# A change to a kernel

A Trainium2 kernel in raw Bass. Each change is traced through the code before it is run; then its result is given, and at the end why.

## The inputs

From the reference program:

~~~python
kernel_name = 'mk_adaln_d2_jaxref_r8_1b7aad'
~~~

The reference program's inputs, by name, type and shape:

~~~text
L0_attn_x: float32 [2, 1024, 128]
L0_attn_Wq: float32 [128, 128]
L0_attn_Wk: float32 [128, 128]
L0_attn_Wv: float32 [128, 128]
L0_ffn_cn_w1: float32 [128, 128]
L0_ffn_cn_b1: float32 [128]
L0_ffn_cn_w2: float32 [128, 64]
L0_ffn_cn_b2: float32 [64]
L0_ffn_cn_w3: float32 [64, 32]
L0_ffn_cn_b3: float32 [32]
L0_ffn_cn_w4: float32 [32, 1]
L0_ffn_cn_b4: float32 [1]
L0_ffn_gc_w1: float32 [128, 64]
L0_ffn_gc_b1: float32 [64]
L0_ffn_gc_w2: float32 [64, 32]
L0_ffn_gc_b2: float32 [32]
L0_ffn_gc_w3: float32 [32, 1]
L0_ffn_gc_b3: float32 [1]
L0_ffn_adaptive_range: float32 [1]
L0_c: float32 [2, 128]
L0_wmod: float32 [128, 768]
L1_attn_norm_w: float32 [2, 128]
L1_attn_in_proj_w: float32 [2, 512, 128]
L1_attn_conv_w: float32 [2, 256, 4]
L1_attn_conv_b: float32 [2, 256]
L1_attn_x_proj_w: float32 [2, 40, 256]
L1_attn_dt_w: float32 [2, 256, 8]
L1_attn_dt_b: float32 [2, 256]
L1_attn_A_log: float32 [2, 256, 16]
L1_attn_Dp: float32 [2, 256]
L1_attn_out_w: float32 [2, 128, 256]
L1_ffn_ln_gamma: float32 [128]
L1_ffn_ln_beta: float32 [128]
L1_ffn_router_w: float32 [128, 8]
L1_ffn_gate_up_w: float32 [8, 128, 1024]
L1_ffn_down_w: float32 [8, 512, 128]
L1_ffn_shared_gate_up_w: float32 [128, 256]
L1_ffn_shared_down_w: float32 [128, 128]
L1_c: float32 [2, 128]
L1_wmod: float32 [128, 768]
~~~

## The kernel

This version passes the check below. Parts that the changes do not touch are left out, as marked.

~~~python
from contextlib import ExitStack
import numpy as np
import concourse.bass as bass
from concourse import mybir
# ... lines 5 to 10 stand in the diff
P = 128
NB = 2
S = 1024
D = 128
TOK = NB * S
NT = TOK // P
TB = S // P
CH = 512
NC = TOK // CH
H, HD = 16, 8
BH = NB * H
DI, DS, DTR, KW = 256, 16, 8, 4
NBLK = DI // P
# ... lines 24 to 29 stand in the diff
NCK = 1 + (S - P) // STEP
assert P + (NCK - 1) * STEP == S
EPS = 1e-5
BETA = 0.6
CPL_COLS = ("cn_b1", "cn_b2", "cn_b3", "cn_w4", "cn_b4", "gc_b1", "gc_b2", "gc_w3", "gc_b3", "adaptive_range")
class Sig:
    def __init__(self, nc, ctx, name):
        self.sem = ctx.enter_context(nc.semaphore(name))
        self.n = 0
    def up(self, by=1):
        self.n += by
        return self.sem, by
    def at(self):
        return self.sem, self.n
class Ring:
    def __init__(self, nc, ctx):
        self.full = [ctx.enter_context(nc.semaphore(f"bank_full{k}")) for k in range(8)]
        self.free = [ctx.enter_context(nc.semaphore(f"bank_free{k}")) for k in range(8)]
        self.used = [0] * 8
        self.tiles, self.first, self.turn = [], 0, 0
    def bind(self, tiles, first=0):
        self.tiles, self.first, self.turn = tiles, first, 0
    def take(self):
        i = self.turn % len(self.tiles)
        self.turn += 1
        k = self.first + i
        use = self.used[k]
        self.used[k] += 1
        return Bank(self.tiles[i], (self.free[k], use), (self.full[k], use + 1), (self.free[k], use + 1))
class Bank:
    def __init__(self, ps, open_, full, left):
        self.ps, self.open, self.full, self.left = ps, open_, full, left
def wait_from(engine, sem, n):
    if n > 0:
        engine.wait_ge(sem, n)
def build(nc, A, out):
    ctx = ExitStack()
    with ctx:
        K = Kernel(nc, ctx, A, out)
# ... lines 69 to 74 left out
class Kernel:
    def __init__(self, nc, ctx, A, out):
        self.nc, self.ctx, self.A, self.out = nc, ctx, A, out
        self.pe, self.ve, self.ac, self.po, self.sp = nc.tensor, nc.vector, nc.scalar, nc.gpsimd, nc.sync
        self.ring = Ring(nc, ctx)
    def sb(self, scope, name, shape, dt=F32):
        return scope.enter_context(self.nc.sbuf_tensor(name, shape, dt))
    def banks(self, scope, name, n, first=0, wide=1):
        shape = [P, CH] if wide == 1 else [P, wide, CH]
        return [scope.enter_context(self.nc.psum_tensor(f"{name}{k}", shape, F32)) for k in range(n)]
    def sig(self, name):
        return Sig(self.nc, self.ctx, name)
# ... lines 87 to 93 left out
    def constants(self):
        A, ctx, pe, ve, ac, po, sp = self.A, self.ctx, self.pe, self.ve, self.ac, self.po, self.sp
        sb = lambda n, s, d=F32: self.sb(ctx, n, s, d)
        self.X = sb("x", [P, NT, D])
        self.HT = sb("h_t", [P, TOK])
        self.N = sb("normed", [P, NT, D])
        self.ident = sb("ident", [P, P])
        self.identb = sb("identb", [P, P], BF16)
        self.half = sb("minus_half", [P, NT])
# ... lines 103 to 111 left out
        self.mrow = [sb(f"mod_row{l}", [P, NB, 6, D]) for l in range(2)]
# ... lines 113 to 115 left out
        self.in_k = self.sig("in_ident")
        self.in_w = self.sig("in_weights")
# ... lines 118 to 121 left out
        self.ln_stats, self.ln_aggr, self.ln_eps, self.ln_root, self.normed = (
            self.sig(n) for n in ("ln_stats", "ln_aggr", "ln_eps", "ln_root", "normed"))
        self.mod_v, self.mod_g = self.sig("mod_vector"), self.sig("mod_gpsimd")
        for l in range(2):
            ac.dma_start(self.cT[l][:], A[f"cT{l}"]).then_inc(*self.in_c[l].up(16))
            ac.dma_start(self.wmod[l][:], A[f"L{l}_wmod"]).then_inc(*self.in_c[l].up(16))
        for b in range(NB):
            sp.dma_start(self.X[:, b * TB:(b + 1) * TB, :],
                         A["L0_attn_x"][b].rearrange("(k p) d -> p k d", p=P)).then_inc(*self.in_x[b].up(16))
        sp.dma_start(self.ident[:], A["k_ident"]).then_inc(*self.in_k.up(16))
        po.memset(self.half[:], -0.5).then_inc(*self.const_set.up())
        self.half_set = self.const_set.at()
        ac.wait_ge(*self.in_k.at())
        ac.activation(self.identb[:], self.ident[:], ACT.Copy).then_inc(*self.identb_set.up())
    def ac_silu_c(self, l):
        self.ac.wait_ge(*self.in_c[l].at())
        self.ac.activation(self.sil[l][:], self.cT[l][:], ACT.Silu).then_inc(*self.silu_c.up())
    def pe_mod_cols(self, l):
        pe, bank = self.pe, self.ring.take()
# ... lines 141 to 149 left out
        ve, m, step = self.ve, self.mcol[l], self.col_step
# ... lines 151 to 171 left out
        pe, ve, ac = self.pe, self.ve, self.ac
# ... lines 173 to 193 left out
    def po_finish_rows(self, l, rows_in):
        po, step, n = self.po, self.gate_rows, NB * D
        row = lambda i: self.mrow[l][:, :, i, :]
# ... lines 197 to 204 left out
        po = self.po
# ... lines 206 to 211 left out
    def layer_norm(self, src, ready):
        ve = self.ve
        def ve_stats(b):
            for m in ready[b]:
                ve.wait_ge(*m)
            tiles = range(b * TB, (b + 1) * TB)
# ... lines 218 to 234 left out
    def turn(self, normed, scale, bias, extra=(), to=None):
        pe, ve, ac = self.pe, self.ve, self.ac
        def pe_turn(c, bank):
            wait_from(pe, *bank.open)
            for j in range(4):
                pe.wait_ge(*normed[4 * c + j])
                mm = pe.transpose(bank.ps[:, j * P:(j + 1) * P], self.N[:, 4 * c + j, :], self.ident[:])
            mm.then_inc(bank.full[0], 1)
        def ac_turn(c, bank, dst):
            for m in extra:
                ac.wait_ge(*m)
            ac.wait_ge(*bank.full)
            ac.activation(dst, bank.ps[:], ACT.Identity, scale=scale(c // 2),
                          bias=bias(c // 2) if bias else 0.0).then_inc(bank.left[0], 1)
        def ve_turn(c, bank, dst):
            for m in extra:
                ve.wait_ge(*m)
            ve.wait_ge(*bank.full)
            if bias:
                ve.tensor_scalar(dst, bank.ps[:], scale(c // 2), bias(c // 2), ALU.mult, ALU.add).then_inc(
                    bank.left[0], 1)
            else:
                ve.tensor_scalar(dst, bank.ps[:], scale(c // 2), None, ALU.mult).then_inc(bank.left[0], 1)
        done = []
        pe.wait_ge(*self.in_k.at())
        for c in range(NC):
            bank = self.ring.take()
            pe_turn(c, bank)
            (ac_turn, ve_turn)[c % 2](c, bank, to(c) if to else self.HT[:, c * CH:(c + 1) * CH])
            done.append(bank.left)
        return done
    PARTS = ((0, TB), (TB, 3 * TB // 2), (3 * TB // 2, NT))
    def add_gated(self, src, l, i, ready):
        ve, po = self.ve, self.po
        def gated(engine, step, lo, hi, marks):
            b, n = lo // TB, hi - lo
            for m in marks:
                engine.wait_ge(*m)
            row = self.mrow[l][:, b, i:i + 1, :].to_broadcast([P, n, D])
            engine.tensor_tensor(src[:, lo:hi, :], src[:, lo:hi, :], row, ALU.mult).then_inc(*step.up())
            engine.wait_ge(*step.at())
            engine.tensor_tensor(self.X[:, lo:hi, :], self.X[:, lo:hi, :], src[:, lo:hi, :], ALU.add).then_inc(
                *step.up())
            return step.at()
        done = []
        for k, (lo, hi) in enumerate(self.PARTS):
            done.append(gated(po, self.mod_g, lo, hi, ready[k]) if k == 2 else gated(ve, self.mod_v, lo, hi, ready[k]))
        return done
    def mod_rows(self, dst, src, l, shift, normed):
        ve, po = self.ve, self.po
        def shifted(engine, step, lo, hi):
            b, n = lo // TB, hi - lo
            row = lambda i: self.mrow[l][:, b, i:i + 1, :].to_broadcast([P, n, D])
# ... lines 288 to 294 left out
        for k, (lo, hi) in enumerate(self.PARTS):
            done.append(shifted(po, self.mod_g, lo, hi) if k == 2 else shifted(ve, self.mod_v, lo, hi))
        return done
    def attention(self):
        nc, A, pe, ve, ac, po, sp = self.nc, self.A, self.pe, self.ve, self.ac, self.po, self.sp
        with ExitStack() as scope:
# ... lines 301 to 343 left out
            SC = float(HD) ** -0.5
# ... lines 345 to 615 left out
        A, pe, ve, ac, sp = self.A, self.pe, self.ve, self.ac, self.sp
# ... lines 617 to 797 left out
    def mamba(self):
        nc, A, pe, ve, ac, po, sp = self.nc, self.A, self.pe, self.ve, self.ac, self.po, self.sp
        with ExitStack() as scope:
# ... lines 801 to 885 left out
            for l in range(NL):
                with ExitStack() as pre:
                    self.ring.bind(self.banks(pre, f"m{l}_ps", 4))
                    wide = [pre.enter_context(nc.psum_tensor(f"m{l}_wide{k}", [P, S], F32)) for k in range(2)]
# ... lines 890 to 900 left out
        ve, step = self.ve, self.tri_set
# ... lines 902 to 912 left out
        ve, ac = self.ve, self.ac
        N, ssq = self.N, self.stat[:, :, 0]
# ... lines 915 to 931 left out
    def mamba_inputs(self, l, wide, xm_ready, rms, in_w):
        pe, ve, ac, po, sp = self.pe, self.ve, self.ac, self.po, self.sp
        N, hp, xb, zs, delta, du, dr = self.N, self.hp, self.xb, self.zs, self.delta, self.du, self.dr
        iw, xw, cw, cb, dtw, nw, ring = self.iw, self.xw, self.cw, self.cb, self.dtw, self.nw, self.ring
# ... lines 936 to 942 left out
        normed = []
# ... lines 944 to 950 left out
        ht = self.turn(normed, lambda b: nw[:, l:l + 1], None, (in_w,),
                       to=lambda c: hp[:, chunk[c][0], KW - 1 + chunk[c][1]:KW - 1 + chunk[c][1] + CH])
# ... lines 953 to 958 left out
        conv, low, mids, read_low, dx = {}, {}, {}, {}, {}
# ... lines 960 to 1106 left out
        def pe_du_turn(b, c, n, bank):
# ... lines 1108 to 1110 left out
            for i in range(n):
                for blk in range(NBLK):
                    lo, to = (c + i) * STEP, i * DI + blk * P
# ... lines 1114 to 1169 left out
        def turn_time(b):
            bank = ring.take()
            pe_b_turn(b, bank)
            ready = [ve_b_turn(b, bank)]
# ... lines 1174 to 1178 left out
            banks = []
# ... lines 1180 to 1183 left out
        for c in range(NC):
# ... lines 1185 to 1187 left out
            summed = ve_taps(c, bank)
# ... lines 1189 to 1207 left out
        for engine in (pe, ac, po, ve, sp):
            for m in last:
                engine.wait_ge(*m)
    def mamba_out(self, l, last_y):
        pe, ve, ring = self.pe, self.ve, self.ring
        zs, ow = self.zs, self.ow
        def pe_out(c, bank):
# ... lines 1215 to 1217 left out
            for j in range(4):
                t = 4 * c + j
                b, off = t // TB, (t % TB) * P
# ... lines 1221 to 1236 left out
    def mamba_scan(self, l):
        nc, pe, ve, ac, po, sp = self.nc, self.pe, self.ve, self.ac, self.po, self.sp
        with ExitStack() as scope:
            vps = [scope.enter_context(nc.psum_tensor(f"v{l}_{k}", [P, S], F32)) for k in range(NBLK)]
            hps = scope.enter_context(nc.psum_tensor(f"h{l}", [P, S], F32))
            yps = scope.enter_context(nc.psum_tensor(f"y{l}", [P, S], F32))
# ... lines 1243 to 1252 left out
            def sp_c_row(b, n):
# ... lines 1254 to 1256 left out
                sp.dma_start(csb[g % 3][:], self.c_dram[l, b, n:n + 1, :].to_broadcast([P, S])).then_inc(
                    *c_in[g % 3].up(16))
            def ac_filter(b, n):
                g = state(b, n)
                wait_from(ac, vmm.sem, NBLK * (g - 2))
                for c in range(NCK):
                    lo = c * STEP + DS if c else 0
                    w = ac.activation(wf[g % 3][:, lo:c * STEP + P], tri[min(c, 1)][:], ACT.Copy,
                                      scale=self.bT[b][:, c, n:n + 1])
                w.then_inc(*wset.up())
            def ac_decay(b, n):
                for blk in range(NBLK):
                    u = NBLK * state(b, n) + blk
                    wait_from(ac, hs.sem, u - 3)
                    ac.activation(da[u % 4], delta[:, blk, b, :], ACT.Exp,
                                  scale=am[:, l, blk, n:n + 1]).then_inc(*decay.up())
# ... lines 1273 to 1278 left out
            def po_skip(b):
                wait_from(po, gated.sem, NBLK * (NB * l + b))
                po.tensor_scalar(yacc, xb[:, 1, b, :], self.dp[:, l, 1:2], None, ALU.mult).then_inc(*skip.up())
# ... lines 1282 to 1290 left out
            def ve_scan(b, n, blk):
# ... lines 1292 to 1296 left out
                ve.tensor_tensor_scan((hps[:], hh)[blk], da[u % 4], vps[blk][:], 0.0, ALU.mult, ALU.add).then_inc(*hs.up())
            def ve_output(b, n):
# ... lines 1299 to 1302 left out
                ve.tensor_tensor(yp[0], hps[:], csb[g % 3][:], ALU.mult).then_inc(*ys.up())
            def po_output(b, n):
# ... lines 1305 to 1308 left out
                po.tensor_tensor(yp[1], hh, csb[g % 3][:], ALU.mult).then_inc(*yg.up())
# ... lines 1310 to 1313 left out
                po.tensor_tensor(yacc, yacc, yp[1], ALU.add).then_inc(*added.up())
            def pe_sum(b, n):
                pe.wait_ge(ys.sem, state(b, n) + 1)
                for c in range(2):
                    mm = pe.matmul(yps[:, c * CH:(c + 1) * CH], self.ident[:], yp[0][:, c * CH:(c + 1) * CH],
                                   start=False, stop=(n == DS - 1), skip_group_check=True)
                mm.then_inc(*ysum.up())
            def ve_gate(b, blk):
                ve.wait_ge((ysum, added)[blk].sem, state(b, DS - 1) + 1)
                y = (yps[:], yacc)[blk]
                ve.tensor_tensor(zs[:, blk, b, :], zs[:, blk, b, :], y, ALU.mult).then_inc(*gated.up())
# ... lines 1325 to 1334 left out
            for g, (b, n) in enumerate(states):
# ... lines 1336 to 1354 left out
                if g + 1 < len(states):
                    pe_momentum(*states[g + 1], 1)
            for blk in range(NBLK):
                y_ready[NB - 1] = ve_gate(NB - 1, blk)
            return y_ready
    def experts(self):
        nc, A, pe, ve, ac, po, sp = self.nc, self.A, self.pe, self.ve, self.ac, self.po, self.sp
        with ExitStack() as scope:
            sb = lambda n, s, d=F32: self.sb(scope, n, s, d)
            in_w = self.in_w
            gam, bet = sb("ln_gamma", [P, 1]), sb("ln_beta", [P, 1])
            rw, iota = sb("router_w", [P, E]), sb("iota", [P, E])
            sgu, sdn = sb("shared_gate_up", [P, 2 * P]), sb("shared_down", [P, D])
# ... lines 1368 to 1573 stand in the diff
        for b in range(NB):
            for m in marks[b]:
                sp.wait_ge(*m)
            sp.dma_start(self.out[b].rearrange("(k p) d -> p k d", p=P),
                         self.X[:, b * TB:(b + 1) * TB, :]).then_inc(*stored.up(16))
        sp.wait_ge(*stored.at())
def _layout(inputs):
    f = {k: np.ascontiguousarray(v) for k, v in inputs.items()}
    a = {"L0_attn_x": f["L0_attn_x"]}
    for l in range(2):
        a[f"cT{l}"] = f[f"L{l}_c"].T
        a[f"L{l}_wmod"] = f[f"L{l}_wmod"]
    for n in "qkv":
# ... lines 1587 to 1603 left out
    a["out_wT"] = m["out_w"].transpose(2, 0, 1).reshape(NBLK, P, NL, D).transpose(1, 0, 2, 3)
# ... lines 1605 to 1607 left out
    a["gate_up_w"] = f["L1_ffn_gate_up_w"]
    a["down_w"] = f["L1_ffn_down_w"].reshape(E, FB, P, D).transpose(0, 2, 1, 3)
# ... lines 1610 to 1615 left out
    for to, frm, sign in ((0, 2, 1.0), (1, 3, -1.0), (2, 0, -1.0), (3, 1, 1.0)):
# ... lines 1617 to 1619 left out
    a["k_iota"] = np.tile(np.arange(E, dtype=np.float32), (P, 1))
# ... lines 1621 to 1632 left out
~~~

## The check

Each version is built for the chip and then run in the instruction-level simulator with its race detector on. The run must end, and the outputs must be finite and agree with the reference within bounds. A version can fail by a data race, a semaphore race, a deadlock, NaN or inf, wrong values, a read of memory that it has not written, or a refusal by the build. The simulator fills memory that was never written with NaN and refuses most reads of bytes that still belong to an earlier tile. The race detector takes semaphore waits and drains, with what follows from them, as order. Queue order serves between TensorE's matmuls and transposes, except in the row-tile case below; on another engine it does not order a compute instruction's write after an earlier compute instruction's read, whatever the distance. It also counts as data races, when nothing orders them, two engines on one PSUM bank and 32-partition quadrant, reads included; two matmuls from different row tiles of one tiling mode into one bank and quadrant; and two Pool instructions in which different Q7 cores both read or both write the same 16 partitions, the cores being counted from each operand's start partition. A wait on an engine's compute instruction covers its earlier compute instructions. Most reads of SBUF or PSUM bytes last written under another tensor's name are refused, padding included.

## Change 1, to the kernel above

~~~diff
--- before.py
+++ after.py
@@ -5,6 +5,7 @@
 F32 = mybir.dt.float32
 BF16 = mybir.dt.bfloat16
 U32 = mybir.dt.uint32
+I32 = mybir.dt.int32
 ALU = mybir.AluOpType
 ACT = mybir.ActivationFunctionType
 AX_X = mybir.AxisListType.X
@@ -24,6 +25,7 @@
 NL = 2
 E, FF = 8, 512
 FB = FF // P
+NTILE = (2 * TOK + E * (P - 1)) // P
 R2 = 2 * DS
 LOW = slice(3 * R2, 3 * R2 + DTR)
 STEP = P - DS
@@ -1368,206 +1370,415 @@
             for t, n in ((gam, "ln_gamma"), (bet, "ln_beta"), (rw, "router_w"), (iota, "k_iota"),
                          (sgu, "shared_gate_up_w"), (sdn, "shared_down_w")):
                 ac.dma_start(t[:], A[n]).then_inc(*in_w.up(16))
-            gu = [sb(f"gate_up{s}", [P, 2 * FF]) for s in range(2)]
-            dn = [sb(f"down{s}", [P, FB, D]) for s in range(2)]
+            gu_all = sb("gate_up_all", [P, E * 2 * FF])
+            dn_all = sb("down_all", [P, E * FF])
+            gu = [sb(f"gate_up{s}", [P, 2 * FF]) for s in range(3)]
+            dn = [sb(f"down{s}", [P, FF]) for s in range(3)]
             hm = sb("moe_in", [P, NT, D])
-            acc = sb("moe_out", [P, NT, D])
+            acc = sb("moe_shared", [P, NT, D])
             lg = sb("logits", [P, NT, E])
             top = sb("top_values", [P, NT, 8])
             idx = sb("top_index", [P, NT, 8], U32)
             idf = sb("top_index_f", [P, NT, 8])
-            comb = sb("combine", [P, E, NT])
-            e2, w1, w2 = sb("exp_second", [P, NT]), sb("weight1", [P, NT]), sb("weight2", [P, NT])
+            e2, wt = sb("exp_second", [P, NT]), sb("weights", [P, 2 * NT])
             mk = [sb(f"mask{i}", [P, NT, E]) for i in range(2)]
-            gc = [sb(f"gate{i}", [P, CH]) for i in range(2)]
-            sg = [sb(f"silu_gate{i}", [P, CH]) for i in range(2)]
-            act = [sb(f"hidden{i}", [P, FB, CH]) for i in range(2)]
-            got = [self.sig(f"expert_in{s}") for s in range(2)]
-            gu_mm, clip, gate, hid, dn_mm, summed = (
-                self.sig(n) for n in ("gate_up_mm", "clipped", "gate_silu", "hidden", "down_mm", "summed"))
-            sh_gate, top_step, exp2 = (self.sig(n) for n in ("shared_silu", "top_step", "exp_second_done"))
-            def sp_fetch(e, s):
-                wait_from(sp, dn_mm.sem, NC * (e - 1))
-                sp.dma_start(gu[s][:], A["gate_up_w"][e:e + 1].rearrange("a d f -> (a d) f")).then_inc(*got[s].up(16))
-                sp.dma_start(dn[s][:], A["down_w"][e:e + 1].rearrange("a p k d -> (a p) k d")).then_inc(*got[s].up(16))
-            sp_fetch(0, 0)
+            both, off = sb("mask_both", [P, NT, E]), sb("offset", [P, E, NT])
+            tot, inc, first = (sb(n, [P, E, NT]) for n in ("tile_count", "count_to", "not_first"))
+            more, nte, end, base = sb("more_tiles", [P, E, NT]), *(sb(n, [P, E]) for n in ("tiles", "tile_end", "tile_base"))
+            slot, sloti, pos = sb("slot", [P, 2 * NT]), sb("slot_i", [P, 2 * NT], I32), sb("slot_pos", [P, 2 * NT])
+            ones, before = sb("ones", [P, P]), sb("before", [P, P])
+            at_p, at_t = sb("at_pos", [P, P]), sb("at_tile", [P, NTILE])
+            code, trash = sb("code", [P, 2 * NT]), sb("trash_row", [P, NTILE])
+            A1, B1 = sb("one_hot_pos", [P, 2 * NT, P]), sb("one_hot_tile", [P, 2 * NT, 2, NTILE])
+            past, eid = sb("past", [P, NTILE, E]), sb("expert_of", [P, NTILE], I32)
+            eidf, low, high = (sb(n, [P, NTILE]) for n in ("expert_of_f", "row_low", "row_high"))
+            src, dst = sb("row_from", [P, NTILE], U32), sb("row_to", [P, NTILE], U32)
+            ws = sb("slot_weight", [P, NTILE])
+            got = A1[:].rearrange("p (i t) d -> p i t d", i=2)
+            shg, shu = hm[:].rearrange("p t d -> p (t d)"), sb("shared_up", [P, TOK])[:]
+            xg = [sb(f"tile_rows{s}", [P, D]) for s in range(3)]
+            xt = [sb(f"tile_t{s}", [P, P]) for s in range(2)]
+            gc = [sb(f"gate{s}", [P, CH]) for s in range(2)]
+            sg = [sb(f"silu_gate{s}", [P, CH]) for s in range(2)]
+            hd = [sb(f"hidden{s}", [P, CH]) for s in range(2)]
+            yo = [sb(f"tile_out{s}", [P, D]) for s in range(3)]
+            n_dram = nc.dram_tensor("moe_normed", (TOK, D), F32, kind="Internal").ap()
+            y_dram = nc.dram_tensor("moe_out_rows", (2 * TOK + NTILE * P, D), F32, kind="Internal").ap()
+            (w_in, n_put, fixed, route, exp2, sh_step, weigh, x_mm, x_out, w_copy, d_copy, up_mm, clip, gate, hid, dn_mm,
+             y_out, y_in, mixed) = (self.sig(n) for n in (
+                "experts_in", "normed_put", "route_const", "route", "exp_second_done", "shared_step", "weigh", "x_mm", "x_out",
+                "gate_up_copy", "down_copy", "gate_up_mm", "clipped", "gate_silu", "hidden", "down_mm", "y_out", "y_in",
+                "mixed"))
+            x_in = [self.sig(f"x_in{s}") for s in range(3)]
+            y_put = [self.sig(f"y_put{s}") for s in range(3)]
+            for e in range(E):
+                sp.dma_start(gu_all[:, e * 2 * FF:(e + 1) * 2 * FF],
+                             A["gate_up_w"][e:e + 1].rearrange("a d f -> (a d) f")).then_inc(*w_in.up(16))
+                sp.dma_start(dn_all[:, e * FF:(e + 1) * FF].rearrange("p (k d) -> p k d", k=FB),
+                             A["down_w"][e:e + 1].rearrange("a p k d -> (a p) k d")).then_inc(*w_in.up(16))
+            def po_constants():
+                po.iota(at_p[:], [[1, P]], base=0, channel_multiplier=0, allow_small_or_imprecise_dtypes=True).then_inc(
+                    *fixed.up())
+                po.iota(at_t[:], [[P, NTILE]], base=0, channel_multiplier=0, allow_small_or_imprecise_dtypes=True).then_inc(
+                    *fixed.up())
+                po.iota(code[:], [[P, 2 * NT]], base=1, channel_multiplier=1, allow_small_or_imprecise_dtypes=True).then_inc(
+                    *fixed.up())
+                po.iota(trash[:], [[P, NTILE]], base=2 * TOK + 1, channel_multiplier=1,
+                        allow_small_or_imprecise_dtypes=True).then_inc(*fixed.up())
+                po.memset(ones[:], 1.0).then_inc(*fixed.up())
+                po.memset(first[:], 1.0).then_inc(*fixed.up())
+                po.wait_ge(*fixed.at())
+                po.memset(first[:, :, 0:1], 0.0).then_inc(*fixed.up())
+            def ve_constants():
+                ve.wait_ge(*fixed.at())
+                ve.wait_ge(*self.in_k.at())
+                ve.tensor_tensor_scan(before[:], ones[:], self.ident[:], 0.0, ALU.mult, ALU.add).then_inc(*route.up())
+                ve.wait_ge(*route.at())
+                ve.tensor_tensor(before[:], before[:], self.ident[:], ALU.subtract).then_inc(*route.up())
+                return route.at()
+            po_constants()
             normed = self.layer_norm(self.X, [self.x_parts[0:1], self.x_parts[1:3]])
             m = self.mod_rows(hm, self.N, 1, 3, normed)
             normed = self.layer_norm(hm, [m, m])
-            with ExitStack() as pre:
-                ring = self.ring
-                ring.bind(self.banks(pre, "moe_ps", 8))
-                ac.wait_ge(*in_w.at())
-                ht = self.turn(normed, lambda b: gam[:], lambda b: bet[:], (in_w.at(),))
-                pe.wait_ge(*in_w.at())
-                hidden, opened = [None] * NC, []
-                def pe_shared_up(c, half, bank):
+            for b in range(NB):
+                sp.wait_ge(*normed[(b + 1) * TB - 1])
+                sp.dma_start(n_dram[b * S:(b + 1) * S].rearrange("(k p) d -> p k d", p=P),
+                             self.N[:, b * TB:(b + 1) * TB, :]).then_inc(*n_put.up(16))
+            pre = scope.enter_context(ExitStack())
+            ring = self.ring
+            ring.bind(self.banks(pre, "moe_ps", 8))
+            ac.wait_ge(*in_w.at())
+            ht = self.turn(normed, lambda b: gam[:], lambda b: bet[:], (in_w.at(),))
+            pe.wait_ge(*in_w.at())
+            ruled = ve_constants()
+            def pe_logits(bank):
+                for c in range(NC):
                     pe.wait_ge(*ht[c])
-                    wait_from(pe, *bank.open)
-                    pe.matmul(bank.ps[:], sgu[:, half * P:(half + 1) * P], self.HT[:, c * CH:(c + 1) * CH],
-                              start=True, stop=True).then_inc(bank.full[0], 1)
-                def ve_shared_clip(c, bank):
-                    ve.wait_ge(*bank.full)
-                    if c > 1:
-                        ve.wait_ge(sh_gate.sem, c - 1)
-                    ve.tensor_scalar(gc[c % 2][:], bank.ps[:], -10.0, 10.0, ALU.max, ALU.min).then_inc(bank.left[0], 1)
-                def ac_shared_silu(c, bank):
-                    ac.wait_ge(*bank.left)
-                    if c > 1:
-                        ac.wait_ge(*hidden[c - 2])
-                    ac.activation(sg[c % 2][:], gc[c % 2][:], ACT.Silu).then_inc(*sh_gate.up())
-                def ve_shared_hidden(c, bank):
-                    ve.wait_ge(*bank.full)
-                    ve.wait_ge(*sh_gate.at())
-                    ve.tensor_tensor(act[0][:, c, :], sg[c % 2][:], bank.ps[:], ALU.mult).then_inc(bank.left[0], 1)
-                    hidden[c] = bank.left
-                def shared_up(c):
-                    g, u = ring.take(), ring.take()
-                    pe_shared_up(c, 0, g)
-                    pe_shared_up(c, 1, u)
-                    ve_shared_clip(c, g)
-                    ac_shared_silu(c, g)
-                    ve_shared_hidden(c, u)
-                def pe_logits(bank):
-                    for c in range(NC):
-                        pe.wait_ge(*ht[c])
-                    wait_from(pe, *bank.open)
-                    for t in range(NT):
-                        mm = pe.matmul(bank.ps[:, t * E:(t + 1) * E], self.HT[:, t * P:(t + 1) * P], rw[:],
-                                       start=True, stop=True)
-                    mm.then_inc(bank.full[0], 1)
-                def ve_logits(bank):
-                    ve.wait_ge(*bank.full)
-                    ve.tensor_copy(lg[:].rearrange("p t e -> p (t e)"), bank.ps[:, 0:NT * E]).then_inc(bank.left[0], 1)
-                def pe_shared_down(c, bank):
-                    pe.wait_ge(*hidden[c])
-                    wait_from(pe, *bank.open)
-                    for j in range(4):
-                        mm = pe.matmul(bank.ps[:, j * P:(j + 1) * P], act[0][:, c, j * P:(j + 1) * P], sdn[:],
-                                       start=True, stop=True)
-                    mm.then_inc(bank.full[0], 1)
-                def ac_shared_out(c, bank):
-                    ac.wait_ge(*bank.full)
-                    ac.activation(acc[:, 4 * c:4 * c + 4, :].rearrange("p k d -> p (k d)"), bank.ps[:],
-                                  ACT.Copy).then_inc(bank.left[0], 1)
-                    opened.append(bank.left)
-                def ve_top():
-                    for t in range(NT):
-                        ve.max(top[:, t, :], lg[:, t, :]).then_inc(*top_step.up())
-                    ve.wait_ge(*top_step.at())
-                    for t in range(NT):
-                        ve.max_index(idx[:, t, :], top[:, t, :], lg[:, t, :]).then_inc(*top_step.up())
-                    found = top_step.at()
-                    ve.tensor_tensor(e2[:], top[:, :, 1], top[:, :, 0], ALU.subtract).then_inc(*top_step.up())
-                    return found
-                def ac_second():
-                    ac.wait_ge(*top_step.at())
-                    ac.activation(e2[:], e2[:], ACT.Exp).then_inc(*exp2.up())
-                def ve_combine(found):
-                    ve.wait_ge(*found)
-                    ve.tensor_copy(idf[:].rearrange("p t e -> p (t e)"), idx[:].rearrange("p t e -> p (t e)")).then_inc(
-                        *top_step.up())
-                    ve.wait_ge(*exp2.at())
-                    ve.tensor_scalar(w2[:], e2[:], 1.0, None, ALU.add).then_inc(*top_step.up())
-                    ve.wait_ge(*top_step.at())
-                    ve.reciprocal(w1[:], w2[:]).then_inc(*top_step.up())
-                    ve.wait_ge(*top_step.at())
-                    ve.tensor_tensor(w2[:], e2[:], w1[:], ALU.mult).then_inc(*top_step.up())
-                    ve.wait_ge(*top_step.at())
-                    for i, w in ((0, w1), (1, w2)):
-                        ve.tensor_tensor(mk[i][:], idf[:, :, i:i + 1].to_broadcast([P, NT, E]),
-                                         iota[:][:, None, :].to_broadcast([P, NT, E]), ALU.is_equal).then_inc(
-                                             *top_step.up())
-                        ve.wait_ge(*top_step.at())
-                        ve.tensor_tensor(mk[i][:], mk[i][:], w[:][:, :, None].to_broadcast([P, NT, E]),
-                                         ALU.mult).then_inc(*top_step.up())
-                    ve.wait_ge(*top_step.at())
-                    ve.tensor_tensor(comb[:].rearrange("p e t -> p t e"), mk[0][:], mk[1][:], ALU.add).then_inc(
-                        *top_step.up())
-                shared_up(0)
-                shared_up(1)
-                bank = ring.take()
-                pe_logits(bank)
-                shared_up(2)
-                shared_up(3)
-                ve_logits(bank)
-                logits = bank.left
-                for c in range(NC):
+                wait_from(pe, *bank.open)
+                for t in range(NT):
+                    mm = pe.matmul(bank.ps[:, t * E:(t + 1) * E], self.HT[:, t * P:(t + 1) * P], rw[:],
+                                   start=True, stop=True)
+                mm.then_inc(bank.full[0], 1)
+            def ve_logits(bank):
+                ve.wait_ge(*bank.full)
+                ve.tensor_copy(lg[:].rearrange("p t e -> p (t e)"), bank.ps[:, 0:NT * E]).then_inc(bank.left[0], 1)
+            def ve_top(ready):
+                ve.wait_ge(*ready)
+                for t in range(NT):
+                    ve.max(top[:, t, :], lg[:, t, :]).then_inc(*route.up())
+                ve.wait_ge(*route.at())
+                for t in range(NT):
+                    ve.max_index(idx[:, t, :], top[:, t, :], lg[:, t, :]).then_inc(*route.up())
+                ve.tensor_tensor(e2[:], top[:, :, 1], top[:, :, 0], ALU.subtract).then_inc(*route.up())
+                self.second = route.at()
+                ve.wait_ge(*route.at())
+                ve.tensor_copy(idf[:].rearrange("p t e -> p (t e)"), idx[:].rearrange("p t e -> p (t e)")).then_inc(
+                    *route.up())
+                ve.wait_ge(*route.at())
+                for i in range(2):
+                    ve.tensor_tensor(mk[i][:], idf[:, :, i:i + 1].to_broadcast([P, NT, E]),
+                                     iota[:][:, None, :].to_broadcast([P, NT, E]), ALU.is_equal).then_inc(*route.up())
+                ve.wait_ge(*route.at())
+                ve.tensor_tensor(both[:], mk[0][:], mk[1][:], ALU.add).then_inc(*route.up())
+                return route.at()
+            def ac_second():
+                ac.wait_ge(*self.second)
+                ac.activation(e2[:], e2[:], ACT.Exp).then_inc(*exp2.up())
+            def ve_weights():
+                w1, w2 = wt[:, 0:NT], wt[:, NT:]
+                ve.wait_ge(*exp2.at())
+                ve.tensor_scalar(w2, e2[:], 1.0, None, ALU.add).then_inc(*weigh.up())
+                ve.wait_ge(*weigh.at())
+                ve.reciprocal(w1, w2).then_inc(*weigh.up())
+                ve.wait_ge(*weigh.at())
+                ve.tensor_tensor(w2, e2[:], w1, ALU.mult).then_inc(*weigh.up())
+            def pe_counts(masks, bank):
+                pe.wait_ge(*masks)
+                pe.wait_ge(*ruled)
+                wait_from(pe, *bank.open)
+                flat = both[:].rearrange("p t e -> p (t e)")
+                pe.matmul(bank.ps[:, 0:P], before[:], flat, start=True, stop=True)
+                pe.matmul(bank.ps[:, P:2 * P], ones[:], flat, start=True, stop=True).then_inc(bank.full[0], 1)
+            def ve_places(bank):
+                flat = lambda t: t[:].rearrange("p e t -> p (e t)")
+                ve.wait_ge(*bank.full)
+                ve.tensor_copy(tot[:].rearrange("p e t -> p t e"),
+                               bank.ps[:, P:2 * P].rearrange("p (t e) -> p t e", e=E)).then_inc(*route.up())
+                ve.wait_ge(*route.at())
+                ve.tensor_tensor_scan(flat(inc), flat(first), flat(tot), 0.0, ALU.mult, ALU.add).then_inc(*route.up())
+                ve.wait_ge(*route.at())
+                ve.tensor_tensor(more[:], inc[:, :, NT - 1:NT].to_broadcast([P, E, NT]),
+                                 at_t[:, None, 0:NT].to_broadcast([P, E, NT]), ALU.is_gt).then_inc(*route.up())
+                ve.tensor_tensor(off[:], inc[:], tot[:], ALU.subtract).then_inc(*route.up())
+                ve.wait_ge(*route.at())
+                ve.tensor_reduce(nte[:], more[:], AX_X, ALU.add).then_inc(*route.up())
+                ve.tensor_tensor(off[:], off[:], bank.ps[:, 0:P].rearrange("p (t e) -> p e t", e=E), ALU.add).then_inc(
+                    bank.left[0], 1)
+                ve.wait_ge(*route.at())
+                ve.tensor_tensor_scan(end[:], ones[:, 0:E], nte[:], 0.0, ALU.mult, ALU.add).then_inc(*route.up())
+                ve.wait_ge(*route.at())
+                ve.tensor_tensor(base[:], end[:], nte[:], ALU.subtract).then_inc(*route.up())
+                ve.wait_ge(*route.at())
+                ve.wait_ge(*bank.left)
+                ve.scalar_tensor_tensor(out=off[:], in0=base[:][:, :, None].to_broadcast([P, E, NT]), scalar=float(P),
+                                        in1=off[:], op0=ALU.mult, op1=ALU.add).then_inc(*route.up())
+                ve.wait_ge(*route.at())
+                for i in range(2):
+                    ve.tensor_tensor(mk[i][:], mk[i][:], off[:].rearrange("p e t -> p t e"), ALU.mult).then_inc(*route.up())
+                ve.wait_ge(*route.at())
+                for i in range(2):
+                    ve.tensor_reduce(slot[:, i * NT:(i + 1) * NT], mk[i][:], AX_X, ALU.add).then_inc(*route.up())
+                ve.wait_ge(*route.at())
+                ve.tensor_copy(sloti[:], slot[:]).then_inc(*route.up())
+                ve.wait_ge(*route.at())
+                ve.tensor_scalar(sloti[:], sloti[:], P - 1, None, ALU.bitwise_and).then_inc(*route.up())
+                ve.wait_ge(*route.at())
+                ve.tensor_copy(pos[:], sloti[:]).then_inc(*route.up())
+                ve.wait_ge(*route.at())
+                ve.tensor_tensor(slot[:], slot[:], pos[:], ALU.subtract).then_inc(*route.up())
+            def ve_one_hots():
+                both_k = lambda t, n: t[:, :, None].to_broadcast([P, 2 * NT, n])
+                ve.wait_ge(*route.at())
+                ve.wait_ge(*weigh.at())
+                ve.tensor_tensor(B1[:, :, 0, :], both_k(slot[:], NTILE), at_t[:, None, :].to_broadcast([P, 2 * NT, NTILE]),
+                                 ALU.is_equal).then_inc(*route.up())
+                ve.wait_ge(*route.at())
+                ve.tensor_tensor(B1[:, :, 1, :], B1[:, :, 0, :], both_k(wt[:], NTILE), ALU.mult).then_inc(*route.up())
+                ve.wait_ge(*route.at())
+                ve.tensor_tensor(B1[:, :, 0, :], B1[:, :, 0, :], both_k(code[:], NTILE), ALU.mult).then_inc(*route.up())
+                marks, n = [], 8
+                for q in range(0, 2 * NT, n):
+                    ve.tensor_tensor(A1[:, q:q + n, :], pos[:, q:q + n, None].to_broadcast([P, n, P]),
+                                     at_p[:, None, :].to_broadcast([P, n, P]), ALU.is_equal).then_inc(*route.up())
+                    marks += [route.at()] * n
+                return marks
+            def ve_expert_of():
+                ve.wait_ge(*route.at())
+                ve.tensor_scalar(end[:], end[:], float(P), None, ALU.mult).then_inc(*route.up())
+                ve.wait_ge(*route.at())
+                ve.tensor_tensor(past[:], at_t[:, :, None].to_broadcast([P, NTILE, E]),
+                                 end[:][:, None, :].to_broadcast([P, NTILE, E]), ALU.is_ge).then_inc(*route.up())
+                ve.wait_ge(*route.at())
+                ve.tensor_reduce(eidf[:], past[:], AX_X, ALU.add).then_inc(*route.up())
+                ve.wait_ge(*route.at())
+                ve.tensor_scalar(eid[:], eidf[:], float(E - 1), None, ALU.min).then_inc(*route.up())
+                return route.at()
+            def pe_slots(marks, bank):
+                wait_from(pe, *bank.open)
+                for i in range(2 * NT):
+                    pe.wait_ge(*marks[i])
+                    mm = pe.matmul(bank.ps[:, 0:2 * NTILE], A1[:, i, :], B1[:, i].rearrange("p a j -> p (a j)"),
+                                   start=(i == 0), stop=(i == 2 * NT - 1))
+                mm.then_inc(bank.full[0], 1)
+            def ve_rows(bank):
+                num = bank.ps[:, 0:NTILE]
+                ve.wait_ge(*bank.full)
+                ve.tensor_scalar(low[:], num, -1.0, 0.0, ALU.add, ALU.max).then_inc(*route.up())
+                ve.wait_ge(*route.at())
+                ve.tensor_scalar(high[:], low[:], float(TOK), float(TOK), ALU.is_ge, ALU.mult).then_inc(*route.up())
+                ve.wait_ge(*route.at())
+                ve.tensor_tensor(src[:], low[:], high[:], ALU.subtract).then_inc(*route.up())
+                rows_from = route.at()
+                ve.wait_ge(*route.at())
+                ve.scalar_tensor_tensor(out=high[:], in0=num, scalar=0.0, in1=trash[:], op0=ALU.is_equal,
+                                        op1=ALU.mult).then_inc(*route.up())
+                ve.tensor_copy(ws[:], bank.ps[:, NTILE:2 * NTILE]).then_inc(*route.up())
+                ve.wait_ge(*route.at())
+                ve.scalar_tensor_tensor(out=dst[:], in0=num, scalar=-1.0, in1=high[:], op0=ALU.add,
+                                        op1=ALU.add).then_inc(bank.left[0], 1)
+                return rows_from, bank.left
+            def pe_shared_up(c, half, bank):
+                wait_from(pe, *bank.open)
+                pe.matmul(bank.ps[:], sgu[:, half * P:(half + 1) * P], self.HT[:, c * CH:(c + 1) * CH],
+                          start=True, stop=True).then_inc(bank.full[0], 1)
+            def ac_shared_up(c, half, bank):
+                ac.wait_ge(*bank.full)
+                ac.activation((shg, shu)[half][:, c * CH:(c + 1) * CH], bank.ps[:], ACT.Copy).then_inc(bank.left[0], 1)
+            def shared_up(c):
+                for half in range(2):
                     bank = ring.take()
-                    pe_shared_down(c, bank)
-                    ac_shared_out(c, bank)
-                ve.wait_ge(*logits)
-                found = ve_top()
-                ac_second()
-                ve_combine(found)
-            for m in hidden + opened + [logits]:
-                pe.wait_ge(*m)
-                ac.wait_ge(*m)
-                ve.wait_ge(*m)
-            ve.wait_ge(*top_step.at())
-            gups = scope.enter_context(nc.psum_tensor("gate_up_ps", [P, 3, 2, CH], F32))
-            dps = scope.enter_context(nc.psum_tensor("down_ps", [P, 2, CH], F32))
-            def pe_up(u, e, c, f, kf, behind):
-                st, s = FB * u + f, e % 2
-                if c == 0 and f == 0:
-                    pe.wait_ge(got[s].sem, 32 * (e // 2 + 1))
-                wait_from(pe, hid.sem, st - behind)
-                for j in range(2):
-                    mm = pe.matmul(gups[:, kf, j, :], gu[s][:, j * FF + f * P:j * FF + (f + 1) * P],
-                                   self.HT[:, c * CH:(c + 1) * CH], start=True, stop=True)
-                mm.then_inc(*gu_mm.up())
-            def ve_clip(st, f, kf):
-                ve.wait_ge(gu_mm.sem, st + 1)
-                wait_from(ve, gate.sem, st - 1)
-                ve.tensor_scalar(gc[f % 2][:], gups[:, kf, 0, :], -10.0, 10.0, ALU.max, ALU.min).then_inc(*clip.up())
-            def ac_silu(st, f):
-                ac.wait_ge(clip.sem, st + 1)
-                wait_from(ac, hid.sem, st - 1)
-                ac.activation(sg[f % 2][:], gc[f % 2][:], ACT.Silu).then_inc(*gate.up())
-            def ve_hidden(u, c, f, kf):
-                ve.wait_ge(gate.sem, FB * u + f + 1)
-                wait_from(ve, dn_mm.sem, u - 1)
-                ve.tensor_tensor(act[c % 2][:, f, :], sg[f % 2][:], gups[:, kf, 1, :], ALU.mult).then_inc(*hid.up())
-            def pe_down(u, s, c):
-                pe.wait_ge(hid.sem, FB * (u + 1))
-                wait_from(pe, summed.sem, 4 * (u - 1))
-                for j in range(4):
-                    for f in range(FB):
-                        mm = pe.matmul(dps[:, c % 2, j * P:(j + 1) * P], act[c % 2][:, f, j * P:(j + 1) * P],
-                                       dn[s][:, f, :], start=(f == 0), stop=(f == FB - 1))
-                mm.then_inc(*dn_mm.up())
-            def ve_add_up(u, e, c):
-                ve.wait_ge(dn_mm.sem, u + 1)
+                    pe_shared_up(c, half, bank)
+                    ac_shared_up(c, half, bank)
+                return bank.left
+            def ve_shared_clip(ready):
+                ve.wait_ge(*ready)
+                ve.tensor_scalar(shg, shg, -10.0, 10.0, ALU.max, ALU.min).then_inc(*sh_step.up())
+            def ac_shared_silu():
+                ac.wait_ge(*sh_step.at())
+                ac.activation(shg, shg, ACT.Silu).then_inc(*sh_step.up())
+            def ve_shared_hidden():
+                ve.wait_ge(*sh_step.at())
+                ve.tensor_tensor(shu, shu, shg, ALU.mult).then_inc(*sh_step.up())
+            def pe_shared_down(c, bank):
+                pe.wait_ge(*sh_step.at())
+                wait_from(pe, *bank.open)
                 for j in range(4):
                     t = 4 * c + j
-                    wait_from(ve, summed.sem, 4 * u)
-                    ve.scalar_tensor_tensor(out=acc[:, t, :], in0=dps[:, c % 2, j * P:(j + 1) * P],
-                                            scalar=comb[:, e, t:t + 1], in1=acc[:, t, :], op0=ALU.mult,
-                                            op1=ALU.add).then_inc(*summed.up())
-            k, late = 0, None
-            for e in range(E):
-                for c in range(NC):
-                    u = NC * e + c
+                    mm = pe.matmul(bank.ps[:, j * P:(j + 1) * P], shu[:, t * P:(t + 1) * P], sdn[:], start=True, stop=True)
+                mm.then_inc(bank.full[0], 1)
+            def ac_shared_out(c, bank):
+                ac.wait_ge(*bank.full)
+                ac.activation(acc[:, 4 * c:4 * c + 4, :].rearrange("p k d -> p (k d)"), bank.ps[:],
+                              ACT.Copy).then_inc(bank.left[0], 1)
+                return bank.left
+            bank = ring.take()
+            pe_logits(bank)
+            ve_logits(bank)
+            masks = ve_top(bank.left)
+            ac_second()
+            shared_up(0)
+            shared_up(1)
+            bank = ring.take()
+            pe_counts(masks, bank)
+            ve_weights()
+            ve_places(bank)
+            counted = bank.left
+            shared_up(2)
+            shared_in = shared_up(3)
+            hot = ve_one_hots()
+            experts_known = ve_expert_of()
+            bank = ring.take()
+            pe_slots(hot, bank)
+            ve_shared_clip(shared_in)
+            rows_from, rows_to = ve_rows(bank)
+            ac_shared_silu()
+            ve_shared_hidden()
+            shared = []
+            for c in range(NC):
+                bank = ring.take()
+                pe_shared_down(c, bank)
+                shared.append(ac_shared_out(c, bank))
+            for mark in (*shared, counted, rows_to, shared_in):
+                pe.wait_ge(*mark)
+            pre.close()
+            xps = scope.enter_context(nc.psum_tensor("tile_t_ps", [P, 2, CH], F32))
+            gups = scope.enter_context(nc.psum_tensor("gate_up_ps", [P, 2, 2, CH], F32))
+            yps = scope.enter_context(nc.psum_tensor("down_ps", [P, 2, CH], F32))
+            def po_gather(j):
+                s = j % 3
+                wait_from(po, x_mm.sem, j - 2)
+                po.indirect_dma_start(xg[s][:], None, n_dram, bass.IndirectOffsetOnAxis(src[:, j:j + 1], 0)).then_inc(
+                    *x_in[s].up(16))
+            def pe_tile_turn(j):
+                pe.wait_ge(x_in[j % 3].sem, 16 * (j // 3 + 1))
+                wait_from(pe, x_out.sem, j - 1)
+                pe.transpose(xps[:, j % 2, 0:P], xg[j % 3][:], self.ident[:]).then_inc(*x_mm.up())
+            def ve_tile_turn(j):
+                ve.wait_ge(x_mm.sem, j + 1)
+                wait_from(ve, up_mm.sem, 2 * (j - 1))
+                ve.tensor_scalar(xt[j % 2][:], xps[:, j % 2, 0:P], gam[:], bet[:], ALU.mult, ALU.add).then_inc(*x_out.up())
+            def ac_weights(j):
+                e = ac.value_load(eid[0:1, j:j + 1], min_val=0, max_val=E - 1)
+                wait_from(ac, up_mm.sem, 2 * (j - 2))
+                ac.activation(gu[j % 3][:], gu_all[:, bass.ds(e * (2 * FF), 2 * FF)], ACT.Copy).then_inc(*w_copy.up())
+            def ve_weights_down(j):
+                e = ve.value_load(eid[0:1, j:j + 1], min_val=0, max_val=E - 1)
+                wait_from(ve, dn_mm.sem, j - 2)
+                ve.tensor_copy(dn[j % 3][:], dn_all[:, bass.ds(e * FF, FF)]).then_inc(*d_copy.up())
+            def pe_up(j):
+                pe.wait_ge(x_out.sem, j + 1)
+                pe.wait_ge(w_copy.sem, j + 1)
+                wait_from(pe, hid.sem, j - 1)
+                for half in range(2):
                     for f in range(FB):
-                        pe_up(u, e, c, f, k % 3, 2)
-                        ve_clip(FB * u + f, f, k % 3)
-                        ac_silu(FB * u + f, f)
-                        if late:
-                            ve_hidden(*late)
-                        late = (u, c, f, k % 3)
-                        if f == 1:
-                            if u:
-                                pe_down(u - 1, ((u - 1) // NC) % 2, (c - 1) % NC)
-                                ve_add_up(u - 1, (u - 1) // NC, (c - 1) % NC)
-                            if c == 0 and e + 1 < E:
-                                sp_fetch(e + 1, (e + 1) % 2)
-                        k += 1
-            ve_hidden(*late)
-            u = NC * E - 1
-            pe_down(u, 1, NC - 1)
-            ve_add_up(u, E - 1, NC - 1)
-            ready = [summed.at()]
-            self.x_parts = self.add_gated(acc, 1, 5, [ready, ready, ready])
+                        mm = pe.matmul(gups[:, j % 2, half, f * P:(f + 1) * P],
+                                       gu[j % 3][:, half * FF + f * P:half * FF + (f + 1) * P], xt[j % 2][:],
+                                       start=True, stop=True)
+                    mm.then_inc(*up_mm.up())
+            def ve_clip(j):
+                ve.wait_ge(up_mm.sem, 2 * j + 1)
+                wait_from(ve, gate.sem, j - 1)
+                ve.tensor_scalar(gc[j % 2][:], gups[:, j % 2, 0, :], -10.0, 10.0, ALU.max, ALU.min).then_inc(*clip.up())
+            def ac_silu(j):
+                ac.wait_ge(clip.sem, j + 1)
+                wait_from(ac, hid.sem, j - 1)
+                ac.activation(sg[j % 2][:], gc[j % 2][:], ACT.Silu).then_inc(*gate.up())
+            def ve_hidden(j):
+                ve.wait_ge(gate.sem, j + 1)
+                ve.wait_ge(up_mm.sem, 2 * j + 2)
+                wait_from(ve, dn_mm.sem, j - 1)
+                ve.tensor_tensor(hd[j % 2][:], sg[j % 2][:], gups[:, j % 2, 1, :], ALU.mult).then_inc(*hid.up())
+            def pe_down(j):
+                pe.wait_ge(hid.sem, j + 1)
+                pe.wait_ge(d_copy.sem, j + 1)
+                wait_from(pe, y_out.sem, j - 1)
+                for f in range(FB):
+                    mm = pe.matmul(yps[:, j % 2, 0:D], hd[j % 2][:, f * P:(f + 1) * P], dn[j % 3][:, f * D:(f + 1) * D],
+                                   start=(f == 0), stop=(f == FB - 1))
+                mm.then_inc(*dn_mm.up())
+            def ac_tile_out(j):
+                ac.wait_ge(dn_mm.sem, j + 1)
+                if j >= 3:
+                    ac.wait_ge(y_put[j % 3].sem, 16 * (j // 3))
+                ac.activation(yo[j % 3][:], yps[:, j % 2, 0:D], ACT.Copy, scale=ws[:, j:j + 1]).then_inc(*y_out.up())
+            def po_scatter(j):
+                s = j % 3
+                po.wait_ge(y_out.sem, j + 1)
+                po.indirect_dma_start(y_dram, bass.IndirectOffsetOnAxis(dst[:, j:j + 1], 0), yo[s][:], None).then_inc(
+                    *y_put[s].up(16))
+            def ve_add_shared(t):
+                row = self.mrow[1][:, t // TB, 5, :]
+                ve.tensor_tensor(acc[:, t, :], acc[:, t, :], row, ALU.mult).then_inc(*mixed.up())
+                ve.wait_ge(*mixed.at())
+                ve.tensor_tensor(self.X[:, t, :], self.X[:, t, :], acc[:, t, :], ALU.add).then_inc(*mixed.up())
+            for engine in (ac, ve):
+                engine.wait_ge(*experts_known)
+                engine.wait_ge(*w_in.at())
+            ac.wait_ge(*rows_to)
+            ve.wait_ge(*shared[-1])
+            po.wait_ge(*n_put.at())
+            po.wait_ge(*rows_from)
+            for j in range(3):
+                po_gather(j)
+                ac_weights(j)
+            po.wait_ge(*rows_to)
+            for j in range(2):
+                pe_tile_turn(j)
+                ve_tile_turn(j)
+                ve_weights_down(j)
+            pe_up(0)
+            ve_clip(0)
+            ac_silu(0)
+            ve_hidden(0)
+            for j in range(NTILE):
+                if j + 2 < NTILE:
+                    pe_tile_turn(j + 2)
+                    ve_tile_turn(j + 2)
+                if j + 3 < NTILE:
+                    ac_weights(j + 3)
+                if j + 1 < NTILE:
+                    pe_up(j + 1)
+                    ve_clip(j + 1)
+                    ac_silu(j + 1)
+                    ve_hidden(j + 1)
+                pe_down(j)
+                if j + 2 < NTILE:
+                    ve_weights_down(j + 2)
+                ac_tile_out(j)
+                if 4 <= j < 4 + NT:
+                    ve_add_shared(j - 4)
+                if j + 3 < NTILE:
+                    po_gather(j + 3)
+                po_scatter(j)
+            def sp_rows(b):
+                for i in range(2):
+                    lo = i * TOK + b * S
+                    sp.dma_start(got[:, i, b * TB:(b + 1) * TB, :],
+                                 y_dram[lo:lo + S].rearrange("(k p) d -> p k d", p=P)).then_inc(*y_in.up(16))
+            def add_rows(engine, step, lo, hi):
+                engine.wait_ge(*y_in.at())
+                engine.tensor_tensor(got[:, 0, lo:hi, :], got[:, 0, lo:hi, :], got[:, 1, lo:hi, :], ALU.add).then_inc(
+                    *step.up())
+                return [step.at()]
+            for s in range(3):
+                sp.wait_ge(*y_put[s].at())
+            for b in range(NB):
+                sp_rows(b)
+            ve.wait_ge(*mixed.at())
+            po.wait_ge(*mixed.at())
+            ready = [add_rows(*((po, self.mod_g) if k == 2 else (ve, self.mod_v)), lo, hi)
+                     for k, (lo, hi) in enumerate(self.PARTS)]
+            self.x_parts = self.add_gated(got[:, 0], 1, 5, ready)
     def store(self):
         sp, stored = self.sp, self.sig("stored")
         marks = (self.x_parts[0:1], self.x_parts[1:3])
~~~

### Trace

1. Hunks in order.
 - `I32` is added; `NTILE = (4096 + 8*127)//128 = 39`.
 - Experts: dense per-expert loops become routed tiles. New SBUF includes `gu_all`, `dn_all`, `A1`, `B1`, index tables and ring buffers of 3 and 2 slots.
 - Two DRAM tensors: `n_dram` [2048,128] and `y_dram` [9088,128].
 - The 8-bank ring is closed early; then `xps` (2 banks), `gups` (4) and `yps` (2).
 - New semaphores: `route`, `fixed`, `weigh`, `x_in[3]`, `y_put[3]` and per-stage counters. The end runs `add_rows`, then `add_gated` on `got[:, 0]`, a view of `A1`.

2. Space. PSUM: 2+4+2 = 8 banks, exactly full, after `pre.close()`. SBUF in KiB: weights 32+16+12+6, `hm`/`acc`/`shu` 24, `A1` 16, `B1` 9.75, `gc`/`sg`/`hd` 12, the rest about 15: roughly 143. Visible long-lived tensors (`X`, `HT`, `N`, `mrow`) take 36 more. Some constants are left out, so no exact total forms; the visible part stays well below the 208 KiB that the Trainium skill's SBUF page calls usable.

3. Tile count. The sum of ceil(c_e/128) with sum c_e = 4096 is at most floor(5112/128) = 39, so every slot has a tile. `more` compares a count of at most 2048 with `at_t[:, None, 0:NT]` = 0,128,...,1920: exactly ceil(c/128).

4. Prefix matrix. The scan gives `before[p,f]` = 1 for f ≥ p; subtracting `ident` leaves f > p. As lhsT, out[m] sums k < m: an exclusive rank. `first` is 0 at t=0, so `inc` restarts per expert, and `off = inc - tot` is exclusive over tiles. Then `off` adds the rank and 128*`base`. Each dependent pair has `ve.wait_ge(*route.at())`; the `off` update that increments `bank.left` is followed by `ve.wait_ge(*bank.left)`. Numbers are right.

5. Row codes. `code` = 1 + p + 128*i with i = choice*16 + t, so 1..4096. `slot` keeps 128*tile after subtracting `pos`, matching `at_t`. The matmul gives `num`, zero for an empty slot. `low = max(num-1,0)`; `src = low - 2048` when low ≥ 2048: a row in 0..2047. `dst` = num-1, or 4096+p+128j when empty: greatest 4096+127+4864 = 9087, inside 9088 rows. All rows are distinct, which the DMA page requires within one scatter. Empty slots read row 0, finite, and carry weight 0.

6. Is `B1[:, :, 0, :]` multiplied by `code` before `pe_slots` reads it? The marks are taken after later `A1` writes on the same engine, and a wait on an instruction covers earlier ones. `B1[:,:,1]` reads slot 0 before its in-place multiply, with a wait between. `pe_slots` has one accumulation group in its bank, `start=(i == 0)`. The two `start=True` matmuls in `pe_counts` use disjoint columns and neither accumulates later, so clearing bits costs nothing.

7. Reuse of `hm` as `shg`. ScalarE writes it after `bank.full`; PE had waited every `ht[c]` in `pe_logits`, which needs the second normalisation finished reading `hm`. Closed. `sh_step` goes VectorE 1, ScalarE 2, VectorE 3, each waiting the previous, so the increments are ordered.

8. Bank hand-over: PE waits `shared`, `counted`, `rows_to`, `shared_in`. The `turn` readers are covered by the `ht` waits, the logits reader by `masks`, the shared-up reads by `shared_in`. The new names read only columns written under them: `0:P`, the whole CH by four f, `0:D`.

9. Pipeline by hand.
 - Gather j waits `x_mm` ≥ j-2, so slot j%3 (tile j-3) was transposed. j=3 waits 1; j=38 waits 36. `x_in[j%3]` reaches 16*(j//3+1) with one DMA in flight per slot.
 - Turn j waits `x_out` ≥ j-1; `xt[j%2]` waits `up_mm` ≥ 2(j-1), covering ups 0..j-2.
 - `gu[j%3]` waits `up_mm` ≥ 2(j-2), covering j-3. `dn[j%3]` waits `dn_mm` ≥ j-2.
 - `gups[j%2]` waits `hid` ≥ j-1; VectorE clips half 0 after 2j+1 while PE is in half 1, another bank.
 - `yps` waits `y_out` ≥ j-1; `yo` waits `y_put[j%3]` ≥ 16*(j//3).
 The slots agree.

10. Deadlock? Trip 0: PE turn 2, up 1, down 0; VectorE turn 2 needs `up_mm` 2 from up 0, issued earlier; ScalarE weights 3 need the same. Middle j=20: VectorE hidden 21 needs `dn_mm` 20, from down 19 in the previous trip; ScalarE `tile_out(20)` needs down 20, which needs hid 21. Pool gather 23 needs `x_mm` 21, then scatter 20. At j=38 only down, out and scatter remain. No cycle.

11. Scatters j and j+1 both name `y_dram` with no wait between. Is that a race? The rows differ (step 5), so no byte is shared; a detector that took the whole tensor as written would object, and the code cannot settle that. SP then waits all three `y_put` at 13*16. Rows 0..4095 are each written once, so `sp_rows` reads nothing unwritten. `n_dram` is covered by `po.wait_ge(*n_put.at())`; its `N` source waits the last normalisation of the half. The lines that write `N` are left out.

12. `got` over `A1`: the DMA write follows `y_put`, hence `y_out`, `dn_mm` and PE after `pe_slots`. `add_rows` waits all four loads (64). `X` from `ve_add_shared` is covered by `mixed` on both engines, `acc` by `ve.wait_ge(*shared[-1])`. The gate row multiplies the shared and routed sums separately, equal by distribution.

13. Early writes: `po_constants()` and 16 SP loads start at scope entry, over bytes an earlier scope may have held. The old code likewise issued SP and ScalarE DMAs there, but Pool wrote later. The closing waits of the earlier scopes are left out; no printed line shows a missing one.

14. Operands. `value_load` follows `experts_known` on both engines, and the index is bounded by `min` with E-1. Bitwise-and is on int32. Each VectorE instruction has at most one PSUM input; Pool touches none. The 39 loads per engine need registers, on which the Trainium skill does not say.

15. Weighing: no printed line yields a certain fault. The residual risks are the unordered scatters, Pool's early constants over old memory, and builder limits on registers. The riskiest new access is the scatter through `y_dram`, closed by `sp.wait_ge(*y_put[s].at())` with distinct `dst`. The forecast is a pass, with a data race as the likeliest alternative.

Verdict before the run: it passes the check (chance of passing: 69 in 100).

### Result

The version passed the check. It also gave the right result on a Trainium2 chip.

## Why change 1 passed

A near version failed with a data race:

~~~text
RaceCondition: Single-core race (core 0)
WRITE(moe_out_rows) without proper synchronization with prior op WRITE(moe_out_rows) that updates y_put0 to 176, but this WRITE only waited on y_put0 >= 160. Both are SDMA packets (numbered per (queue, engine) ring, over the whole run, in the order their producers registered them): prior is packet #64 on SWDGE queue 0 (qPoolDynamic) engine 12; current is packet #66 on SWDGE queue 0 (qPoolDynamic) engine 12: same ring (engine 12), but no packet from #64 up to (not including) #66 carries DMB or WB, and a bit on the later packet itself orders nothing before it. Remedy: DMB or WB on the earlier pa [cut]
[cut]
~~~

From that version to this one (the hunks that bear on the fault; 2 others are left out):

~~~diff
--- before.py
+++ after.py
@@ -1389,5 +1389,5 @@
             ones, before = sb("ones", [P, P]), sb("before", [P, P])
             at_p, at_t = sb("at_pos", [P, P]), sb("at_tile", [P, NTILE])
-            code, trash = sb("code", [P, 2 * NT]), sb("trash_row", [P, 1])
+            code, trash = sb("code", [P, 2 * NT]), sb("trash_row", [P, NTILE])
             A1, B1 = sb("one_hot_pos", [P, 2 * NT, P]), sb("one_hot_tile", [P, 2 * NT, 2, NTILE])
             past, eid = sb("past", [P, NTILE, E]), sb("expert_of", [P, NTILE], I32)
@@ -1404,5 +1404,5 @@
             yo = [sb(f"tile_out{s}", [P, D]) for s in range(3)]
             n_dram = nc.dram_tensor("moe_normed", (TOK, D), F32, kind="Internal").ap()
-            y_dram = nc.dram_tensor("moe_out_rows", (2 * TOK + P, D), F32, kind="Internal").ap()
+            y_dram = nc.dram_tensor("moe_out_rows", (2 * TOK + NTILE * P, D), F32, kind="Internal").ap()
             (w_in, n_put, fixed, route, exp2, sh_step, weigh, x_mm, x_out, w_copy, d_copy, up_mm, clip, gate, hid, dn_mm,
              y_out, y_in, mixed) = (self.sig(n) for n in (
@@ -1424,5 +1424,5 @@
                 po.iota(code[:], [[P, 2 * NT]], base=1, channel_multiplier=1, allow_small_or_imprecise_dtypes=True).then_inc(
                     *fixed.up())
-                po.iota(trash[:], [[1, 1]], base=2 * TOK + 1, channel_multiplier=1,
+                po.iota(trash[:], [[P, NTILE]], base=2 * TOK + 1, channel_multiplier=1,
                         allow_small_or_imprecise_dtypes=True).then_inc(*fixed.up())
                 po.memset(ones[:], 1.0).then_inc(*fixed.up())
@@ -1581,5 +1581,6 @@
                 rows_from = route.at()
                 ve.wait_ge(*route.at())
-                ve.tensor_scalar(high[:], num, 0.0, trash[:], ALU.is_equal, ALU.mult).then_inc(*route.up())
+                ve.scalar_tensor_tensor(out=high[:], in0=num, scalar=0.0, in1=trash[:], op0=ALU.is_equal,
+                                        op1=ALU.mult).then_inc(*route.up())
                 ve.tensor_copy(ws[:], bank.ps[:, NTILE:2 * NTILE]).then_inc(*route.up())
                 ve.wait_ge(*route.at())
~~~

The easiest place to break is the pair of scatters in flight. `po_scatter(j)` waits only `y_out.sem`, `j + 1`, and `ac_tile_out` waits `y_put` only for tile j-3. So tiles j-1 and j-2 may still be writing `y_dram`. The skill's DMA page says that DMAs on one engine or queue are not ordered without the completion wait, so the addresses have to keep them apart.

Real rows 0..4095 go out once each. Empty slots are kept apart by `po.iota(trash[:], [[P, NTILE]], base=2 * TOK + 1`: after the -1 in `dst`, slot p of tile j gets row 4096 + 128j + p, at most 9087 of 9088.

The near version had `trash` as `[P, 1]`, so slot p of every tile, when empty, got row 4096 + p. Its message fits: `y_put0` reaches 176 at the eleventh scatter of slot 0, tile 30. The later write knew only 160, which is what `ac_tile_out(30)` had waited for. It is likely the scatter of tile 31 or 32, with an empty slot at the same p. The pass shows that the detector compares the rows actually written, not the whole tensor.

The trace in hindsight. The forecast was right. Step 11 decided it, resting on step 5's row count: "The rows differ (step 5), so no byte is shared". That is the real cause, and recounting gives 9087 and 13*16 = 208 as used there. The result settles step 11's doubt about a detector that takes the whole tensor, and step 14's about register limits for the 39 loads per engine. Step 13 rested on left-out closing waits, and step 11 on left-out lines for how `N` is written; the pass shows no race there in the simulator. Step 15 names `sp.wait_ge(*y_put[s].at())` together with distinct `dst`; between scatters one or two tiles apart only the distinct rows protect.

To carry over. Where indirect scatters overlap in flight, check that destination rows, padding rows included, are distinct across all scatters not separated by a completion wait, and not only within one.
